# A change to a kernel

A Trainium2 kernel in raw Bass. Each change is traced through the code before it is run; then its result is given, and at the end why.

## The inputs

From the reference program:

~~~python
kernel_name = 'mk_seq_postln_d1_jaxref_r8_ef3ef9'
_drawn_inputs = setup_inputs
def setup_inputs(seed: int=0):
    np.random.seed(seed)
    _w = jnp.asarray
    def _L0_attn_setup():
        import jax, jax.numpy as jnp
        import numpy as np
        HIDDEN = 512
        NHQ = 32
        NHKV = 8
        HEAD_DIM = HIDDEN // NHQ
        THETA = 10000.0
        def _rope(x, theta_base):
            b, h, s, d = x.shape
            inv_freq = 1.0 / theta_base ** (jnp.arange(0, d, 2, dtype=jnp.float32)[:d // 2] / d)
            freqs = jnp.arange(s, dtype=jnp.float32)[:, None] * inv_freq[None, :]
            cos = jnp.cos(freqs).astype(x.dtype)
            sin = jnp.sin(freqs).astype(x.dtype)
            x1, x2 = (x[..., :d // 2], x[..., d // 2:])
            return jnp.concatenate([x1 * cos - x2 * sin, x2 * cos + x1 * sin], axis=-1)
        key = jax.random.key(seed)
        ks = jax.random.split(key, 5)
        std = 1.0 / np.sqrt(HIDDEN)
        x = jax.random.normal(ks[0], (2, 256, HIDDEN), dtype=jnp.float32)
        Wq = jax.random.normal(ks[1], (HIDDEN, HIDDEN), dtype=jnp.float32) * std
        Wk = jax.random.normal(ks[2], (HIDDEN, NHKV * HEAD_DIM), dtype=jnp.float32) * std
        Wv = jax.random.normal(ks[3], (HIDDEN, NHKV * HEAD_DIM), dtype=jnp.float32) * std
        Wo = jax.random.normal(ks[4], (HIDDEN, HIDDEN), dtype=jnp.float32) * std
        return {'x': x, 'Wq': Wq, 'Wk': Wk, 'Wv': Wv, 'Wo': Wo}
    _L0_attn_in = _L0_attn_setup()
    def _L0_ffn_setup():
        import jax, jax.numpy as jnp
        import numpy as np
        TOP_K = 2
        key = jax.random.key(seed)
        k0, k1, k2 = jax.random.split(key, 3)
        B, S, D, H, E = (4, 256, 512, 512, 8)
        sc = 1.0 / np.sqrt(D).astype(np.float32)
        x = jax.random.normal(k0, (B, S, D), dtype=jnp.float32)
        W_gate = jax.random.normal(k1, (D, E), dtype=jnp.float32) * sc
        b_gate = jnp.zeros((E,), dtype=jnp.float32)
        W_e = jax.random.normal(k2, (E, D, H), dtype=jnp.float32) * sc
        b_e = jnp.zeros((E, H), dtype=jnp.float32)
        return {'x': x, 'W_gate': W_gate, 'b_gate': b_gate, 'W_e': W_e, 'b_e': b_e}
    _L0_ffn_in = _L0_ffn_setup()
    _d = {'L0_attn_x': _L0_attn_in['x'], 'L0_attn_Wq': _L0_attn_in['Wq'], 'L0_attn_Wk': _L0_attn_in['Wk'], 'L0_attn_Wv': _L0_attn_in['Wv'], 'L0_attn_Wo': _L0_attn_in['Wo'], 'L0_ffn_W_gate': _L0_ffn_in['W_gate'], 'L0_ffn_b_gate': _L0_ffn_in['b_gate'], 'L0_ffn_W_e': _L0_ffn_in['W_e'], 'L0_ffn_b_e': _L0_ffn_in['b_e']}
    _x0 = _d['L0_attn_x']
    _d['L0_attn_x'] = jax.random.normal(jax.random.fold_in(jax.random.key(seed), 1), (2, 1024, 512), dtype=_x0.dtype)
    del _x0
    return _d
def setup_inputs(seed=0):
    import zlib
    import numpy as np
    out = dict(_drawn_inputs(seed))
    spreads = {'L0_ffn_b_gate': (0.0, 0.1), 'L0_ffn_b_e': (0.0, 0.1)}
    factors = {}
    for name, (base, spread) in spreads.items():
        noise = np.random.default_rng([zlib.crc32(name.encode()), seed]).standard_normal(out[name].shape)
        drawn = base * np.exp(spread * noise) if base else spread * noise
        out[name] = jnp.asarray(drawn.astype(out[name].dtype))
    for name, factor in factors.items():
        out[name] = (out[name] * factor).astype(out[name].dtype)
    return out
~~~

## The kernel

This version passes the check below. Parts that the changes do not touch are left out, as marked.

~~~python
from contextlib import ExitStack
import concourse.bass as bass
from concourse import mybir
# ... lines 4 to 9 stand in the diff
P = 128
B, S, D = 2, 1024, 512
T = B * S
HQ, HKV, DH = 32, 8, 16
G = HQ // HKV
HALF = DH // 2
E = 8
KC = D // P
QT = S // P
CH = 512
# ... lines 20 to 24 left out
QPART = [0, 0, 1, 0, 1, 2]
KPART = [0, 1, 0, 2, 1, 0]
ROWS = len(QPART) * DH
MROW = ROWS
RING = 3
LOADS = 13
# ... lines 31 to 36 stand in the diff
    return max(kb * P - half * CH, 0)
def q_col(h, q):
    return (q // CH * G + h) * CH + q % CH
def max_uses():
    uses = [[], []]
    for qt in range(QT):
        half, rem = qt // 4, qt % 4
# ... lines 44 to 72 left out
NUSE, NPRO = len(SEQ), len(PRO)
# ... lines 74 to 80 left out
def layer(nc, xT, x, wq, wk, wv, wo, wg, bg, we, be, cos, sin, ksin, out):
    ctx = ExitStack()
    with ctx:
        def sb(name, shape, dt):
            return ctx.enter_context(nc.sbuf_tensor(name, shape, dt))
        def sem(name):
# ... lines 87 to 92 stand in the diff
        q_ring = arena[:, 0:6144].bitcast(BF16).rearrange("p (r n) -> p r n", r=RING)
# ... lines 94 to 111 stand in the diff
        o_sb = sb("o_sb", [P, 2, CH], F32)
        rden = sb("rden", [P, 2, 16], F32)
        pmax = sb("pmax", [P, 16, 2], F32)
        nmax = sb("nmax", [P, 2, 16], F32)
        nres = sb("nres", [P, 2, 2, 16], F32)
        nparts = sb("nparts", [P, 2, 48], BF16)
# ... lines 118 to 145 stand in the diff
        w_loaded = sem("w_loaded")
        x_loaded = [sem(f"x_loaded{p}") for p in range(2)]
# ... lines 148 to 157 left out
        const_ready = sem("const_ready")
        const_step = sem("const_step")
# ... lines 160 to 173 left out
        attn_done = sem("attn_done")
# ... lines 175 to 195 stand in the diff
            return [(3 * p + u, p, u) for p in range(2) for u in range(3)]
        @block.sync
        def _(sp):
            for t, src in ((wq_sb, wq), (wk_sb, wk), (wv_sb, wv)):
                sp.dma_start(t[:, :, :], src.rearrange("(k p) n -> p k n", p=P)).then_inc(w_loaded, 16)
            for t, src in ((cos_sb, cos), (sin_sb, sin), (ksin_sb, ksin)):
                sp.dma_start(t[:, :], src).then_inc(w_loaded, 16)
            for c in range(NCHUNK):
                if c >= 2:
                    sp.wait_ge(v_ready, c - 1)
                sp.dma_start(x_ch[:, c % 2], xT[:, c * CH:(c + 1) * CH].rearrange("(k p) t -> p k t", p=P)
# ... lines 207 to 213 stand in the diff
                    rows = slice(g * DH, (g + 1) * DH)
                    src = q_parts[QPART[g], :, bass.ds(n * HALF, HALF)].rearrange("a d x h s -> a d (x h s)")
                    sp.dma_start(q_ring[rows, r], src).then_inc(loaded[r], 16)
                    sp.dma_start(k_ring[rows, r], k_parts[KPART[g], :, bass.ds(n * HALF, HALF)]).then_inc(loaded[r], 16)
                sp.dma_start(v_ring[:, r], v_all[:, bass.ds(n * QT * VW, QT * VW)]).then_inc(loaded[r], 16)
            def max_rows(n, r, mt_at, base):
                for half in range(2):
                    sp.wait_ge(sm_free, base + mt_at[half] + 1)
                    dst = q_ring[MROW:MROW + 3, r, half * G * CH:(half + 1) * G * CH].rearrange("k (c t) -> k c t", t=P)
                    sp.dma_start(dst, mt_sb[:, half, :]).then_inc(mrow_set[half], 16)
# ... lines 224 to 229 left out
            def unit(n, r, load):
                max_rows(n + 1, (r + 1) % RING, MT_AT, NPRO + n * NUSE)
                if load:
                    sp.wait_ge(pv_done, n * NSTEP + NSTEP + 3)
                    load_unit(n + RING, r)
            with sp.Fori(0, 4) as i:
                for k in range(RING):
                    unit(i * RING + k, k, True)
            unit(12, 0, True)
# ... lines 239 to 264 stand in the diff
                    U = b * 6 + u6
                    par = u6 % 2
# ... lines 267 to 269 left out
                    a = rope_t[:, par]
                    if u < 2:
                        pool.tensor_tensor(roped[:, par, 0], a[:, 0], a[:, 1], ALU.subtract)
                        pool.tensor_tensor(roped[:, par, 1], a[:, 2], a[:, 3], ALU.add).then_inc(rope_sum, 1)
                    else:
                        pool.tensor_tensor(roped[:, par, 0], a[:, 0], a[:, 1], ALU.add).then_inc(rope_sum, 1)
            def settle():
                pool.sem_inc(alone, 1)
# ... lines 278 to 296 left out
            def unit(n, with_max):
# ... lines 298 to 302 left out
                for s in range(NSTEP):
                    if s in DIAG:
# ... lines 305 to 307 left out
                        pool.affine_select(out=d, in_=d, compare_op=ALU.is_ge, fill=0.0, base=0,
                                           pattern=[[0, G], [1, P]], channel_multiplier=-1).then_inc(masked, 1)
# ... lines 310 to 313 left out
            with pool.Fori(0, (UNITS - 1) // RING) as i:
                for k in range(RING):
# ... lines 316 to 329 stand in the diff
            act.sem_inc(part1, 2)
            for p in range(2):
                act.sem_inc(stored[p], 16)
            act.sem_inc(exp_done, 2)
            act.sem_inc(o_kept, 2)
            def store_parts(b, p, u, par):
                s0 = p * CH
                for k in range(3):
                    for a in range(2):
                        if u < 2:
                            dst = q_parts[k, a, bass.ds(b * 64 + u * 32, 32), p].rearrange("r h s -> h r s")
                            src = parts[:, par, k, a, :]
                        else:
                            dst = k_parts[k, a, bass.ds(b * 64, 64), s0:s0 + CH]
# ... lines 344 to 350 stand in the diff
                    par = u6 % 2
                    w = 2 if u < 2 else 1
                    act.wait_ge(rope_sum, U + 1 + 2)
                    act.wait_ge(stored[par], (b * 3 + u6 // 2) * NPART + 16)
                    nc.scalar.activation(parts[:, par, 0, 0:w], roped[:, par, 0:w], ACT.Copy).then_inc(part0, 1)
                    if u == 2:
                        act.wait_ge(v_ready, b * 2 + p + 1)
                        dst = v_all[:, bass.ds(b * (HKV * QT * VW), HKV * QT * VW)].rearrange(
                            "p (j t c) -> p t j c", j=HKV, t=QT)[:, 4 * p:4 * p + 4, :, 0:DH]
                        for t in range(4):
                            src = sm[:, p, t * P:(t + 1) * P].rearrange("p (j c) -> p j c", c=DH)
                            ins = nc.scalar.activation(dst[:, t], src, ACT.Copy)
# ... lines 363 to 371 left out
            def unit(n, out_at):
                for s in range(NSTEP):
                    c0 = step_cols(s)
                    w = CH - c0
                    for hp in range(2):
                        act.wait_ge(st_ready, n * (2 * NSTEP) + 2 * s + hp + 1)
                        act.wait_ge(pv_done, n * NSTEP + s + 1)
                        nc.scalar.activation(probs[:, s % 3, 2 * hp:2 * hp + 2, 0:w], st[:, 2 * hp:2 * hp + 2, 0:w],
                                             ACT.Exp, scale=SCALE).then_inc(exp_done, 1)
# ... lines 381 to 387 left out
            with act.Fori(0, (UNITS - 1) // RING) as i:
# ... lines 389 to 411 stand in the diff
            dve.sem_inc(rope_sum, 2)
# ... lines 413 to 419 stand in the diff
                par = u6 % 2
                dve.wait_ge(proj_ready, U + 1)
                dve.wait_ge(rope_sum, U + 1)
                t = rope_t[:, par]
                s0 = p * CH
                c, si, ks = (m[:, s0:s0 + CH] for m in (cos_sb, sin_sb, ksin_sb))
# ... lines 426 to 469 left out
            def use_banks(n, seq, base, sent, own0):
                outs = 0
                for k, use in enumerate(seq):
# ... lines 473 to 485 left out
                    else:
# ... lines 487 to 492 left out
                        nc.vector.tensor_tensor(attn[:, bass.ds(slot, 256)].rearrange("p (q c) -> p q c", c=DH),
                                                o_t[:, :, 0:DH], rden[:, half, :].unsqueeze(2).to_broadcast([P, 16, DH]),
                                                ALU.mult).then_inc(sm_free, 1)
            dve.wait_ge(v_kept, NCHUNK + 2)
            use_banks(0, PRO, 0, None, 0)
            with dve.Fori(0, (UNITS - 1) // RING) as i:
                for k in range(RING):
                    n = i * RING + k
                    use_banks(n, SEQ, NPRO + n * NUSE, n + 1, n * 2)
# ... lines 502 to 557 stand in the diff
            pe.wait_ge(w_loaded, 96)
            with pe.Fori(0, B) as b:
                for p in range(2):
                    pe.wait_ge(x_loaded[p], b * 16 + 16)
                    for u in range(3):
                        pe.wait_ge(rope_mul, b * 6 + 3 * p + u + 1)
                        outs = [(st[:, 2 * u + a], wq_sb, (2 * u + a) * P) for a in range(2)] if u < 2 else [(ot[:, p], wk_sb, 0)]
                        for dst, w, col in outs:
                            for k in range(KC):
                                ins = nc.tensor.matmul(dst, w[:, k, col:col + P], x_ch[:, p, k], start=k == 0, stop=k == KC - 1)
# ... lines 568 to 625 left out
            def unit(n, r, i, seq, steps, next_loads):
                base = NPRO + n * NUSE
                if next_loads is not None:
                    pe.wait_ge(*next_loads)
                for s in range(NSTEP):
                    scores(n, r, s)
                    for k, use in steps[s]:
                        if use != ("mt", 1):
                            bank_use(use, k % 2, n, (r + 1) % RING, base + k, n * 2 + 2)
                    if s:
                        weigh(n, r, s - 1)
# ... lines 637 to 643 stand in the diff
            for k, use in enumerate(PRO):
                bank_use(use, k % 2, 0, 0, k, 0)
            with pe.Fori(0, (UNITS - 1) // RING) as i:
                for k in range(RING):
                    unit(i * RING + k, k, i, SEQ, SEQ_STEPS,
                         (loaded[(k + 1) % RING], (i + (k + 1) // RING) * (LOADS * 16) + LOADS * 16))
# ... lines 650 to 681 stand in the diff
    from concourse.bass_utils import run_bass_kernel_spmd
    x = np.asarray(L0_attn_x).reshape(T, D)
    wq = np.asarray(L0_attn_Wq).reshape(D, 2, 4, G, 2, HALF).transpose(0, 1, 4, 3, 2, 5).reshape(D, D)
    wk = np.asarray(L0_attn_Wk).reshape(D, HKV, 2, HALF).transpose(0, 2, 1, 3).reshape(D, HKV * DH)
    inv = (1.0 / np.float32(10000.0) ** (np.arange(0, DH, 2, dtype=np.float32) / np.float32(DH))).astype(np.float32)
    ang = np.tile((np.arange(S, dtype=np.float32)[:, None] * inv[None, :]).T, (P // HALF, 1))
# ... lines 688 to 698 left out
        args.append(nc.dram_tensor(name, a.shape, mybir.dt.from_np(a.dtype), kind="ExternalInput").ap())
# ... lines 700 to 703 left out
~~~

## The check

Each version is built for the chip and then run in the instruction-level simulator with its race detector on. The run must end, and the outputs must be finite and agree with the reference within bounds. A version can fail by a data race, a semaphore race, a deadlock, NaN or inf, wrong values, a read of memory that it has not written, or a refusal by the build. The simulator fills memory that was never written with NaN and refuses most reads of bytes that still belong to an earlier tile.

## Change 1, to the kernel above

~~~diff
--- before.py
+++ after.py
@@ -4,6 +4,7 @@
 F32 = mybir.dt.float32
 BF16 = mybir.dt.bfloat16
 U32 = mybir.dt.uint32
+I32 = mybir.dt.int32
 ALU = mybir.AluOpType
 ACT = mybir.ActivationFunctionType
 AX = mybir.AxisListType
@@ -31,6 +32,9 @@
 STEPS = [(0, kb) for kb in range(4)] + [(1, kb) for kb in range(8)]
 NSTEP = len(STEPS)
 DIAG = [s for s, (half, kb) in enumerate(STEPS) if kb * P >= half * CH]
+TILES = 2 * T // P + E - 1
+NT = T // P
+REG = T + P
 VW = 32
 def step_cols(s):
     half, kb = STEPS[s]
@@ -87,6 +91,8 @@
             return ctx.enter_context(nc.semaphore(name))
         q_parts = nc.dram_tensor("q_parts", [3, 2, UNITS * HALF, 2, G, CH], BF16, kind="Internal").ap()
         k_parts = nc.dram_tensor("k_parts", [3, 2, UNITS * HALF, S], BF16, kind="Internal").ap()
+        routed = nc.dram_tensor("routed", [E * REG, D], F32, kind="Internal").ap()
+        experts_out = nc.dram_tensor("experts_out", [TILES * P, D], F32, kind="Internal").ap()
         attn = sb("attn", [P, (UNITS + 1) * CH + P * 4], F32)
         x_ch = attn[:, 0:2 * KC * CH].rearrange("p (b k t) -> p b k t", b=2, k=KC)
         arena = sb("arena", [P, E * KC * D], F32)
@@ -94,18 +100,25 @@
         v_all = arena[:, 6144:10240]
         probs = arena[:, 10240:16384].rearrange("p (b h t) -> p b h t", b=3, h=G)
         we_sb = arena[:, :].rearrange("p (e k n) -> p e k n", e=E, k=KC)
+        early = sb("early", [P, 12288], F32)
+        wq_sb = early[:, 0:2048].rearrange("p (k n) -> p k n", k=KC)
+        wk_sb = early[:, 2048:2560].rearrange("p (k n) -> p k n", k=KC)
+        wv_sb = early[:, 2560:3072].rearrange("p (k n) -> p k n", k=KC)
+        cos_sb, sin_sb, ksin_sb = (early[:, 3072 + S * i:3072 + S * (i + 1)] for i in range(3))
+        resid = early[:, 6144:8192].rearrange("p (b a t) -> p b a t", b=2, a=2)
+        parts = early[:, 8192:11264].bitcast(BF16).rearrange("p (b k a t) -> p b k a t", b=2, k=3, a=2)
+        x1_all = early[:, 0:NT * D]
+        xs = early[:, 8192:9216].rearrange("p (b n) -> p b n", b=2)
+        xs_T = early[:, 9216:10240].rearrange("p (b k n) -> p b k n", b=2, k=KC)
+        y_b = early[:, 10240:11264].rearrange("p (b n) -> p b n", b=2)
+        y_r = early[:, 11264:12288].rearrange("p (b n) -> p b n", b=2)
+        be_sb = attn[:, 0:E * D]
+        got = attn[:, 4096:6144].rearrange("p (b k n) -> p b k n", b=2, k=2)
+        y_out = attn[:, 6144:7168].rearrange("p (b n) -> p b n", b=2)
         k_ring = sb("k_ring", [P, RING, S], BF16)
         v_ring = sb("v_ring", [P, RING, QT * VW], F32)
         rope_t = probs[:, 0:2]
         roped = probs[:, 2].rearrange("p (b a) t -> p b a t", b=2)
-        resid = sb("resid", [P, 2, 2, CH], F32)
-        parts = sb("parts", [P, 2, 3, 2, CH], BF16)
-        wq_sb = sb("wq_sb", [P, KC, D], F32)
-        wk_sb = sb("wk_sb", [P, KC, P], F32)
-        wv_sb = sb("wv_sb", [P, KC, P], F32)
-        cos_sb = sb("cos_sb", [P, S], F32)
-        sin_sb = sb("sin_sb", [P, S], F32)
-        ksin_sb = sb("ksin_sb", [P, S], F32)
         ident = sb("ident", [P, P], F32)
         identb = sb("identb", [P, P], BF16)
         mask = sb("mask", [P, G, P], BF16)
@@ -118,28 +131,50 @@
         mt_sb = sb("mt_sb", [48, 2, P], BF16)
         wo_sb = sb("wo_sb", [P, KC, D], F32)
         wg_sb = sb("wg_sb", [P, KC, E], F32)
-        be_sb = sb("be_sb", [1, E, D], F32)
         bg_sb = sb("bg_sb", [P, E], F32)
-        eidx = sb("eidx", [P, E], F32)
-        ones = sb("ones", [1, P], F32)
+        eidx = sb("eidx", [P, 2, E], F32)
+        eoff = sb("eoff", [P, E], F32)
+        before = sb("before", [P, P], BF16)
+        ones = sb("ones", [P, P], BF16)
+        zeros = sb("zeros", [P, D], F32)
         eps_sb = sb("eps_sb", [P, 1], F32)
-        a_tok = sb("a_tok", [P, D], F32)
+        a_tok = sb("a_tok", [P, 2, D], F32)
         a_T = sb("a_T", [P, KC, P], F32)
         x_T = sb("x_T", [P, KC, P], F32)
-        x_res = sb("x_res", [P, D], F32)
+        x_res = sb("x_res", [P, 2, D], F32)
         z = sb("z", [P, D], F32)
-        x1 = sb("x1", [P, D], F32)
-        act_e = sb("act_e", [P, 2, D], F32)
-        acc = sb("acc", [P, D], F32)
-        y_out = sb("y_out", [P, D], F32)
-        stat = sb("stat", [P, 2, 6], F32)
-        mv = sb("mv", [P, 2, 2], F32)
-        rstd = sb("rstd", [P, 2, 2], F32)
+        x1 = sb("x1", [P, 2, D], F32)
+        stat = sb("stat", [P, 6], F32)
+        mv = sb("mv", [P, 2], F32)
+        rstd = sb("rstd", [P, 2], F32)
         logit = sb("logit", [P, E], F32)
         top = sb("top", [P, 8], F32)
         topi = sb("topi", [P, 8], U32)
         topf = sb("topf", [P, 8], F32)
-        gate = sb("gate", [P, 2, E], F32)
+        hot = sb("hot", [P, 2, E], F32)
+        chosen = sb("chosen", [P, 2, E], BF16)
+        sofar = sb("sofar", [P, 2, E], BF16)
+        rank = sb("rank", [P, E], F32)
+        hrank = sb("hrank", [P, 2, E], F32)
+        posf = sb("posf", [P, 2], F32)
+        pos = sb("pos", [P, 2, 2], U32)
+        pos_all = sb("pos_all", [P, NT, 2], U32)
+        gpos = sb("gpos", [P, 2, 2], U32)
+        steps128 = sb("steps128", [P, E, NT], F32)
+        upto = sb("upto", [P, E, E], F32)
+        tnum = sb("tnum", [1, TILES, E], F32)
+        many = sb("many", [P, E, NT], F32)
+        ntile = sb("ntile", [P, E], F32)
+        cumw = sb("cumw", [P, E, E], F32)
+        cend = sb("cend", [P, E], F32)
+        shift = sb("shift", [P, E], F32)
+        hot_all = sb("hot_all", [P, NT * 2, E], F32)
+        posf_all = sb("posf_all", [P, NT * 2], F32)
+        past = sb("past", [1, TILES, E], F32)
+        pastn = sb("pastn", [1, TILES, E], F32)
+        te = sb("te", [1, 4, TILES], F32)
+        tab = sb("tab", [1, 2, TILES], I32)
+        padtab = sb("padtab", [1, E], I32)
         st = ctx.enter_context(nc.psum_tensor("st", [P, G, CH], F32))
         ot = ctx.enter_context(nc.psum_tensor("ot", [P, 2, CH], F32))
         sm = ctx.enter_context(nc.psum_tensor("sm", [P, 2, CH], F32))
@@ -175,21 +210,38 @@
         w3_loaded = sem("w3_loaded")
         we_loaded = sem("we_loaded")
         a_ready = sem("a_ready")
-        tr_ready = sem("tr_ready")
-        tr_kept = sem("tr_kept")
-        xr_loaded = sem("xr_loaded")
+        trA_ready = sem("trA_ready")
+        trA_kept = sem("trA_kept")
+        trX_ready = sem("trX_ready")
+        trX_kept = sem("trX_kept")
+        xr_loaded = [sem(f"xr_loaded{p}") for p in range(2)]
         y_ready = sem("y_ready")
+        z_done = sem("z_done")
         own3 = sem("own3")
         var_ready = sem("var_ready")
         std_ready = sem("std_ready")
         x1_ready = sem("x1_ready")
+        x1_kept = sem("x1_kept")
         logit_ready = sem("logit_ready")
-        gate_ready = sem("gate_ready")
+        chosen_ready = sem("chosen_ready")
+        rank_ready = sem("rank_ready")
+        pos_ready = sem("pos_ready")
+        sent = [sem(f"sent{p}") for p in range(2)]
+        count_ready = sem("count_ready")
+        tab_ready = sem("tab_ready")
+        padded = sem("padded")
+        xs_loaded = [sem(f"xs_loaded{p}") for p in range(2)]
+        xsT_ready = sem("xsT_ready")
+        xsT_kept = sem("xsT_kept")
         e_ready = sem("e_ready")
-        relu_done = sem("relu_done")
-        acc_done = sem("acc_done")
+        yb_done = sem("yb_done")
+        yr_done = sem("yr_done")
+        y_sent = [sem(f"y_sent{p}") for p in range(2)]
+        gpos_ready = sem("gpos_ready")
+        got_rows = [sem(f"got_rows{p}") for p in range(2)]
+        summed = sem("summed")
         y_done = sem("y_done")
-        y_stored = sem("y_stored")
+        y_stored = [sem(f"y_stored{p}") for p in range(2)]
         block = ctx.enter_context(nc.Block())
         NPART = 6 * 16
         def rope_units():
@@ -207,7 +259,6 @@
                              ).then_inc(x_loaded[c % 2], 16)
             sp.dma_start(wo_sb[:, :, :], wo.rearrange("(k p) n -> p k n", p=P)).then_inc(w3_loaded, 16)
             sp.dma_start(wg_sb[:, :, :], wg.rearrange("(k p) n -> p k n", p=P)).then_inc(w3_loaded, 16)
-            sp.dma_start(be_sb[:, :, :], be.rearrange("(a e) n -> a e n", a=1)).then_inc(w3_loaded, 16)
             sp.dma_start(bg_sb[:, :], bg.rearrange("(a e) -> a e", a=1).to_broadcast([P, E])).then_inc(w3_loaded, 16)
             def load_unit(n, r):
                 for g in range(len(QPART)):
@@ -239,26 +290,64 @@
             unit(13, 1, False)
             unit(14, 2, False)
             sp.wait_ge(attn_done, 1)
+            def load_resid(t, par):
+                sp.wait_ge(z_done, t + 1)
+                sp.dma_start(x_res[:, par], x[bass.ds(t * P, P), :]).then_inc(xr_loaded[par], 16)
+            for par in range(2):
+                load_resid(par, par)
             sp.dma_start(we_sb[:, :, :, :], we.rearrange("e (k p) n -> p e k n", p=P)).then_inc(we_loaded, 16)
-            with sp.Fori(0, T // P) as t:
-                sp.wait_ge(y_done, t + 1)
-                sp.dma_start(x_res[:, :], x[bass.ds(t * P, P), :]).then_inc(xr_loaded, 16)
-                sp.wait_ge(y_done, t + 2)
-                sp.dma_start(out[bass.ds(t * P, P), :], y_out[:, :]).then_inc(y_stored, 16)
-            sp.wait_ge(y_stored, 16 * (T // P) + 16)
+            with sp.Fori(1, NT // 2) as i:
+                for par in range(2):
+                    load_resid(i * 2 + par, par)
+            sp.wait_ge(a_ready, NT)
+            sp.dma_start(be_sb, be.rearrange("(a e) n -> a (e n)", a=1).to_broadcast([P, E * D])).then_inc(we_loaded, 16)
+            sp.wait_ge(tab_ready, 1)
+            for e in range(E):
+                row = sp.value_load(padtab[0:1, e:e + 1], min_val=e * REG, max_val=e * REG + T)
+                sp.dma_start(routed[bass.ds(row, P), :], zeros[:, :]).then_inc(padded, 16)
+            sp.wait_ge(padded, 16 * E)
+            for par in range(2):
+                sp.wait_ge(sent[par], 16 * NT)
+            def load_tile(k, par):
+                sp.wait_ge(xsT_ready, k + 1)
+                row = sp.value_load(tab[0:1, 1, bass.ds(k, 1)], min_val=0, max_val=(E - 1) * REG + T)
+                sp.dma_start(xs[:, par], routed[bass.ds(row, P), :]).then_inc(xs_loaded[par], 16)
+            with sp.Fori(0, TILES // 2) as i:
+                for par in range(2):
+                    load_tile(i * 2 + par, par)
+            load_tile(TILES - 1, 0)
+            with sp.Fori(0, NT // 2) as i:
+                for par in range(2):
+                    t = i * 2 + par
+                    sp.wait_ge(y_done, t + 1 + 1)
+                    sp.dma_start(out[bass.ds(t * P, P), :], y_out[:, par]).then_inc(y_stored[par], 16)
+            for par in range(2):
+                sp.wait_ge(y_stored[par], 16 * (NT // 2) + 16)
         @block.gpsimd
         def _(pool):
             pool.memset(ident[:, :], 0.0).then_inc(const_step, 1)
             pool.memset(identb[:, :], 0.0).then_inc(const_step, 1)
             pool.memset(mask[:, :, :], 0.0).then_inc(const_step, 1)
-            pool.wait_ge(const_step, 3)
+            pool.memset(before[:, :], 1.0).then_inc(const_step, 1)
+            pool.wait_ge(const_step, 5)
             for m in (ident, identb):
                 pool.affine_select(out=m[:, :], in_=m[:, :], compare_op=ALU.not_equal, fill=1.0, base=0,
                                    pattern=[[-1, P]], channel_multiplier=1).then_inc(const_ready, 1)
             pool.affine_select(out=mask[:, :, :], in_=mask[:, :, :], compare_op=ALU.is_ge, fill=MASKED,
                                base=0, pattern=[[0, G], [-1, P]], channel_multiplier=1).then_inc(const_ready, 1)
             pool.memset(v_all[:, :], 1.0).then_inc(const_ready, 1)
-            pool.iota(eidx[:, :], pattern=[[1, E]], base=0, channel_multiplier=0,
+            pool.affine_select(out=before[:, :], in_=before[:, :], compare_op=ALU.is_ge, fill=0.0, base=-1,
+                               pattern=[[1, P]], channel_multiplier=-1).then_inc(const_ready, 1)
+            pool.iota(eidx[:, :, :], pattern=[[0, 2], [1, E]], base=0, channel_multiplier=0,
+                      allow_small_or_imprecise_dtypes=True).then_inc(const_ready, 1)
+            pool.iota(eoff[:, :], pattern=[[REG, E]], base=0, channel_multiplier=0,
+                      allow_small_or_imprecise_dtypes=True).then_inc(const_ready, 1)
+            pool.iota(steps128[:, :, :], pattern=[[0, E], [P, NT]], base=0, channel_multiplier=0,
+                      allow_small_or_imprecise_dtypes=True).then_inc(const_ready, 1)
+            pool.affine_select(out=upto[:, :, :], in_=upto[:, :, :], compare_op=ALU.is_ge, fill=0.0, base=0,
+                               pattern=[[1, E], [-1, E]], channel_multiplier=0).then_inc(const_ready, 1)
+            pool.wait_ge(const_ready, 15)
+            pool.iota(tnum[:, :, :], pattern=[[1, TILES], [0, E]], base=0, channel_multiplier=0,
                       allow_small_or_imprecise_dtypes=True).then_inc(const_ready, 1)
             with pool.Fori(0, B) as b:
                 for u6, p, u in rope_units():
@@ -316,14 +405,43 @@
                     unit(i * RING + k, True)
             unit(UNITS - 1, False)
             pool.wait_ge(attn_done, 1)
-            with pool.Fori(0, B) as b:
-                with pool.Fori(0, QT) as qt:
-                    t = b * QT + qt
-                    pool.wait_ge(y_done, t + 1)
+            pool.sem_inc(trA_ready, 2)
+            pool.sem_inc(x1_kept, 2)
+            def gather_attn(t, par):
+                pool.wait_ge(trA_ready, t + 1)
+                settle()
+                start = CH + (t // QT) * (HKV * CH) + (t % QT) * 64 if isinstance(t, int) else (
+                    CH + (t // QT) * (HKV * CH - QT * 64) + t * 64)
+                src = attn[:, bass.ds(start, HKV * CH)].rearrange("p (j c) -> p j c", c=CH)
+                pool.tensor_copy(a_tok[:, par].rearrange("p (j c) -> p j c", c=64), src[:, :, 0:64]
+                                 ).then_inc(a_ready, 1)
+            def send_rows(t, par):
+                pool.wait_ge(pos_ready, t + 1)
+                settle()
+                for k in range(2):
+                    pool.indirect_dma_start(routed[:, :], bass.IndirectOffsetOnAxis(ap=pos[:, par, k:k + 1], axis=0),
+                                            x1[:, par, :], None).then_inc(sent[par], 16)
+                pool.wait_ge(sent[par], (t // 2) * 32 + 32)
+                settle()
+                pool.tensor_copy(x1_all[:, bass.ds(t * D, D)], x1[:, par, :]).then_inc(x1_kept, 1)
+            gather_attn(0, 0)
+            with pool.Fori(0, NT // 2 - 1) as i:
+                for par in range(2):
+                    gather_attn(i * 2 + par + 1, 1 - par)
+                    send_rows(i * 2 + par, par)
+            gather_attn(NT - 1, 1)
+            send_rows(NT - 2, 0)
+            send_rows(NT - 1, 1)
+            for par in range(2):
+                pool.wait_ge(y_sent[par], 16 * ((TILES + 1 - par) // 2) + 16)
+            with pool.Fori(0, NT // 2) as i:
+                for par in range(2):
+                    pool.wait_ge(gpos_ready, i * 2 + par + 1)
                     settle()
-                    src = attn[:, bass.ds(CH + b * (HKV * CH) + qt * 64, HKV * CH)].rearrange("p (j c) -> p j c", c=CH)
-                    pool.tensor_copy(a_tok[:, :].rearrange("p (j c) -> p j c", c=64), src[:, :, 0:64]
-                                     ).then_inc(a_ready, 1)
+                    for k in range(2):
+                        pool.indirect_dma_start(got[:, par, k, :], None, experts_out[:, :],
+                                                bass.IndirectOffsetOnAxis(ap=gpos[:, par, k:k + 1], axis=0)
+                                                ).then_inc(got_rows[par], 16)
         @block.scalar
         def _(act):
             act.sem_inc(part0, 2)
@@ -344,7 +462,7 @@
                             src = parts[a * 64:(a + 1) * 64, par, k, 0, :]
                         act.dma_start(dst, src).then_inc(stored[par], 16)
             act.sem_inc(v_kept, 2)
-            act.wait_ge(const_ready, 9)
+            act.wait_ge(const_ready, 16)
             with act.Fori(0, B) as b:
                 for u6, p, u in rope_units():
                     U = b * 6 + u6
@@ -389,23 +507,46 @@
                 for k in range(RING):
                     unit(i * RING + k, OT_B)
             unit(UNITS - 1, LAST_B)
-            with act.Fori(0, T // P) as t:
-                for which, dst in enumerate((a_T, x_T)):
-                    act.wait_ge(tr_ready, t * 2 + which + 1)
-                    nc.scalar.activation(dst[:, :, :].rearrange("p k n -> p (k n)"), sm[:, 0], ACT.Copy).then_inc(tr_kept, 1)
-                    if which == 0:
-                        act.wait_ge(var_ready, t * 2 + 1)
-                        nc.scalar.activation(rstd[:, 0, 0:1], mv[:, 0, 1:2], ACT.Sqrt, bias=eps_sb[:, 0:1]
-                                             ).then_inc(std_ready, 1)
-                act.wait_ge(gate_ready, t + 1)
-                for e in range(E):
-                    act.wait_ge(e_ready, t * E + e + 1)
-                    act.wait_ge(acc_done, t * E + e + 1)
-                    nc.scalar.activation(act_e[:, e % 2], st[:, e % 4], ACT.Relu, scale=gate[:, 0, e:e + 1]
-                                         ).then_inc(relu_done, 1)
-                act.wait_ge(var_ready, t * 2 + 2)
-                nc.scalar.activation(rstd[:, 1, 0:1], mv[:, 1, 1:2], ACT.Sqrt, bias=eps_sb[:, 0:1]
-                                     ).then_inc(std_ready, 1)
+            def turn_attn(t):
+                act.wait_ge(trA_ready, t + 1 + 2)
+                nc.scalar.activation(a_T[:, :, :].rearrange("p k n -> p (k n)"), st[:, 0], ACT.Copy).then_inc(trA_kept, 1)
+            def turn_x1(t):
+                act.wait_ge(trX_ready, t + 1)
+                nc.scalar.activation(x_T[:, :, :].rearrange("p k n -> p (k n)"), st[:, 1], ACT.Copy).then_inc(trX_kept, 1)
+            def std(t):
+                act.wait_ge(var_ready, t + 1)
+                nc.scalar.activation(rstd[:, 0:1], mv[:, 1:2], ACT.Sqrt, bias=eps_sb[:, 0:1]).then_inc(std_ready, 1)
+            turn_attn(0)
+            std(0)
+            with act.Fori(0, NT - 1) as t:
+                turn_attn(t + 1)
+                turn_x1(t)
+                std(t + 1)
+            turn_x1(NT - 1)
+            act.sem_inc(xsT_ready, 2)
+            act.sem_inc(e_ready, 2)
+            act.sem_inc(yb_done, 2)
+            act.sem_inc(yr_done, 2)
+            for p in range(2):
+                act.sem_inc(y_sent[p], 16)
+            def turn_tile(k, par):
+                act.wait_ge(xsT_ready, k + 1 + 2)
+                act.wait_ge(e_ready, k + 1)
+                nc.scalar.activation(xs_T[:, par].rearrange("p k n -> p (k n)"), st[:, par], ACT.Copy).then_inc(xsT_kept, 1)
+            def send_tile(k, par):
+                act.wait_ge(yb_done, k + 1 + 2)
+                act.wait_ge(y_sent[par], (k // 2) * 16 + 16)
+                nc.scalar.activation(y_r[:, par], y_b[:, par], ACT.Relu, scale=0.5).then_inc(yr_done, 1)
+                act.wait_ge(yr_done, k + 1 + 2)
+                act.dma_start(experts_out[bass.ds(k * P, P), :], y_r[:, par]).then_inc(y_sent[par], 16)
+            turn_tile(0, 0)
+            with act.Fori(0, TILES // 2) as i:
+                for par in range(2):
+                    turn_tile(i * 2 + par + 1, 1 - par)
+                    send_tile(i * 2 + par, par)
+            send_tile(TILES - 1, 0)
+            with act.Fori(NT, 2 * NT) as t:
+                std(t)
         @block.vector
         def _(dve):
             dve.sem_inc(rope_mul, 3)
@@ -413,7 +554,10 @@
             dve.sem_inc(res0, 2)
             nc.vector.memset(k_ring[MROW:P, :, :], 1.0).then_inc(const_ready, 1)
             nc.vector.memset(o_sb[:, :, :], 1.0).then_inc(const_ready, 1)
+            nc.vector.memset(upto[:, :, :], 1.0).then_inc(const_step, 1)
             nc.vector.memset(ones[:, :], 1.0).then_inc(const_ready, 1)
+            nc.vector.memset(zeros[:, :], 0.0).then_inc(const_ready, 1)
+            nc.vector.memset(sofar[:, :, :], 0.0).then_inc(const_ready, 1)
             nc.vector.memset(eps_sb[:, :], EPS).then_inc(const_ready, 1)
             def products(b, u6, p, u):
                 U = b * 6 + u6
@@ -502,56 +646,132 @@
             use_banks(UNITS - 1, SEQ_LAST + [("ot", 1, 0)], NPRO + (UNITS - 1) * NUSE, None, (UNITS - 1) * 2)
             dve.wait_ge(sm_free, NPRO + (UNITS - 1) * NUSE + len(SEQ_LAST) + 1)
             dve.sem_inc(attn_done, 1)
-            dve.sem_inc(y_done, 1)
-            dve.sem_inc(y_stored, 16)
-            dve.sem_inc(relu_done, 4)
-            dve.sem_inc(acc_done, 2)
-            dve.wait_ge(w3_loaded, 64)
-            OWN = 12
-            def normed(t, which, dst, own):
-                nc.vector.bn_stats(stat[:, which], z[:, :]).then_inc(own3, 1)
+            dve.sem_inc(z_done, 2)
+            dve.wait_ge(w3_loaded, 48)
+            def normed(t, src, dst, own):
+                nc.vector.bn_stats(stat[:, :], src).then_inc(own3, 1)
                 dve.wait_ge(own3, own + 1)
                 dve.sem_inc(alone, 1)
-                nc.vector.bn_aggr(mv[:, which], stat[:, which]).then_inc(var_ready, 1)
-                dve.wait_ge(std_ready, t * 2 + which + 1)
-                nc.vector.reciprocal(rstd[:, which, 1:2], rstd[:, which, 0:1]).then_inc(own3, 1)
+                nc.vector.bn_aggr(mv[:, :], stat[:, :]).then_inc(var_ready, 1)
+                dve.wait_ge(std_ready, t + 1)
+                nc.vector.reciprocal(rstd[:, 1:2], rstd[:, 0:1]).then_inc(own3, 1)
                 dve.wait_ge(own3, own + 2)
-                return nc.vector.tensor_scalar(dst[:, :], z[:, :], mv[:, which, 0:1], rstd[:, which, 1:2],
-                                               ALU.subtract, ALU.mult)
-            with dve.Fori(0, T // P) as t:
-                o = t * OWN
+                return nc.vector.tensor_scalar(dst, src, mv[:, 0:1], rstd[:, 1:2], ALU.subtract, ALU.mult)
+            def norm_tile(t, par, own):
                 dve.wait_ge(y_ready, t + 1)
-                dve.wait_ge(xr_loaded, t * 16 + 16)
-                nc.vector.tensor_tensor(z[:, :], sm[:, 1], x_res[:, :], ALU.add).then_inc(own3, 1)
-                dve.wait_ge(own3, o + 1)
-                normed(t, 0, x1, o + 1).then_inc(x1_ready, 1)
+                dve.wait_ge(xr_loaded[par], (t // 2) * 16 + 16)
+                nc.vector.tensor_tensor(z[:, :], st[:, 2 + par], x_res[:, par], ALU.add).then_inc(z_done, 1)
+                dve.wait_ge(z_done, t + 1 + 2)
+                dve.wait_ge(x1_kept, t + 1)
+                normed(t, z[:, :], x1[:, par], own).then_inc(x1_ready, 1)
+            def route_tile(t, par, own):
                 dve.wait_ge(logit_ready, t + 1)
-                nc.vector.tensor_tensor(logit[:, :], ot[:, 0, 0:E], bg_sb[:, :], ALU.add).then_inc(own3, 1)
-                dve.wait_ge(own3, o + 4)
+                nc.vector.tensor_tensor(logit[:, :], ot[:, par, 0:E], bg_sb[:, :], ALU.add).then_inc(own3, 1)
+                dve.wait_ge(own3, own + 1)
                 dve.sem_inc(alone, 1)
                 nc.vector.max(top[:, :], logit[:, :]).then_inc(own3, 1)
-                dve.wait_ge(own3, o + 5)
+                dve.wait_ge(own3, own + 2)
                 dve.sem_inc(alone, 1)
                 nc.vector.max_index(topi[:, :], top[:, :], logit[:, :]).then_inc(own3, 1)
-                dve.wait_ge(own3, o + 6)
+                dve.wait_ge(own3, own + 3)
                 nc.vector.tensor_copy(topf[:, :], topi[:, :]).then_inc(own3, 1)
-                dve.wait_ge(own3, o + 7)
-                nc.vector.tensor_scalar(gate[:, 1, :], eidx[:, :], topf[:, 0:1], 0.5, ALU.is_equal, ALU.mult).then_inc(own3, 1)
-                nc.vector.tensor_scalar(logit[:, :], eidx[:, :], topf[:, 1:2], 0.5, ALU.is_equal, ALU.mult).then_inc(own3, 1)
-                dve.wait_ge(own3, o + 9)
-                nc.vector.tensor_tensor(gate[:, 0, :], gate[:, 1, :], logit[:, :], ALU.add).then_inc(gate_ready, 1)
-                for e in range(E):
-                    dve.wait_ge(relu_done, t * E + e + 1 + 4)
-                    if e == 0:
-                        nc.vector.tensor_copy(acc[:, :], act_e[:, 0]).then_inc(acc_done, 1)
-                    else:
-                        dve.wait_ge(acc_done, t * E + e + 2)
-                        nc.vector.tensor_tensor(acc[:, :], acc[:, :], act_e[:, e % 2], ALU.add).then_inc(acc_done, 1)
-                dve.wait_ge(acc_done, t * E + E + 2)
-                nc.vector.tensor_tensor(z[:, :], x1[:, :], acc[:, :], ALU.add).then_inc(own3, 1)
-                dve.wait_ge(own3, o + 10)
-                dve.wait_ge(y_stored, t * 16 + 16)
-                normed(t, 1, y_out, o + 10).then_inc(y_done, 1)
+                dve.wait_ge(own3, own + 4)
+                nc.vector.tensor_tensor(hot[:, :, :], eidx[:, :, :], topf[:, 0:2].unsqueeze(2).to_broadcast([P, 2, E]),
+                                        ALU.is_equal).then_inc(own3, 1)
+                dve.wait_ge(own3, own + 5)
+                nc.vector.tensor_tensor(chosen[:, par], hot[:, 0], hot[:, 1], ALU.add).then_inc(chosen_ready, 1)
+                dve.wait_ge(chosen_ready, t + 1)
+                nc.vector.tensor_tensor(sofar[:, 1 - par], sofar[:, par], chosen[:, par], ALU.add).then_inc(own3, 1)
+                dve.wait_ge(rank_ready, t + 1)
+                nc.vector.tensor_tensor(rank[:, :], sm[:, par, 0:E], eoff[:, :], ALU.add).then_inc(own3, 1)
+                dve.wait_ge(own3, own + 7)
+                nc.vector.tensor_tensor(hrank[:, :, :], hot[:, :, :], rank[:, :].unsqueeze(1).to_broadcast([P, 2, E]),
+                                        ALU.mult).then_inc(own3, 1)
+                dve.wait_ge(own3, own + 8)
+                nc.vector.tensor_reduce(posf[:, :], hrank[:, :, :], AX.X, ALU.add).then_inc(own3, 1)
+                dve.wait_ge(own3, own + 9)
+                nc.vector.tensor_copy(pos[:, par], posf[:, :]).then_inc(pos_ready, 1)
+                nc.vector.tensor_copy(posf_all[:, bass.ds(t * 2, 2)], posf[:, :])
+                nc.vector.tensor_copy(hot_all[:, bass.ds(t * 2, 2)], hot[:, :, :]).then_inc(own3, 1)
+            norm_tile(0, 0, 0)
+            with dve.Fori(0, NT // 2 - 1) as i:
+                for par in range(2):
+                    t = i * 2 + par
+                    norm_tile(t + 1, 1 - par, t * 12 + 2)
+                    route_tile(t, par, t * 12 + 4)
+            t = NT - 2
+            norm_tile(t + 1, 1, t * 12 + 2)
+            route_tile(t, 0, t * 12 + 4)
+            route_tile(t + 1, 1, t * 12 + 14)
+            own = NT * 12
+            def step(ins):
+                nonlocal own
+                ins.then_inc(own3, 1)
+                own += 1
+                dve.wait_ge(own3, own)
+            dve.wait_ge(count_ready, 1)
+            cnt = sm[:, 0, 0:E]
+            step(nc.vector.tensor_tensor(padtab[:, :], cnt[0:1], eoff[0:1, :], ALU.add))
+            step(nc.vector.tensor_tensor(many[:, :, :], cnt.unsqueeze(2).to_broadcast([P, E, NT]), steps128[:, :, :], ALU.is_gt))
+            step(nc.vector.tensor_reduce(ntile[:, :], many[:, :, :], AX.X, ALU.add))
+            step(nc.vector.tensor_tensor(cumw[:, :, :], ntile[:, :].unsqueeze(1).to_broadcast([P, E, E]), upto[:, :, :], ALU.mult))
+            step(nc.vector.tensor_reduce(cend[:, :], cumw[:, :, :], AX.X, ALU.add))
+            step(nc.vector.tensor_tensor(past[:, :, :], cend[0:1, :].unsqueeze(1).to_broadcast([1, TILES, E]), tnum[:, :, :], ALU.is_le))
+            step(nc.vector.tensor_reduce(te[:, 0], past[:, :, :], AX.X, ALU.add))
+            step(nc.vector.tensor_tensor(pastn[:, :, :], past[:, :, :], ntile[0:1, :].unsqueeze(1).to_broadcast([1, TILES, E]), ALU.mult))
+            step(nc.vector.tensor_reduce(te[:, 1], pastn[:, :, :], AX.X, ALU.add))
+            step(nc.vector.tensor_scalar(te[:, 2], te[:, 0], float(E), None, ALU.is_lt))
+            step(nc.vector.tensor_tensor(te[:, 3], tnum[:, :, 0], te[:, 1], ALU.subtract))
+            step(nc.vector.tensor_scalar(te[:, 3], te[:, 3], float(P), None, ALU.mult))
+            step(nc.vector.tensor_scalar(te[:, 1], te[:, 0], float(REG), None, ALU.mult))
+            step(nc.vector.tensor_tensor(te[:, 3], te[:, 3], te[:, 1], ALU.add))
+            step(nc.vector.tensor_tensor(tab[:, 1], te[:, 3], te[:, 2], ALU.mult))
+            step(nc.vector.tensor_tensor(tab[:, 0], te[:, 0], te[:, 2], ALU.mult))
+            dve.sem_inc(tab_ready, 1)
+            step(nc.vector.tensor_tensor(shift[:, :], cend[:, :], ntile[:, :], ALU.subtract))
+            step(nc.vector.tensor_scalar(shift[:, :], shift[:, :], float(P), None, ALU.mult))
+            step(nc.vector.tensor_tensor(shift[:, :], shift[:, :], eoff[:, :], ALU.subtract))
+            step(nc.vector.tensor_tensor(hot_all[:, :, :], hot_all[:, :, :],
+                                         shift[:, :].unsqueeze(1).to_broadcast([P, NT * 2, E]), ALU.mult))
+            posn = many[:, 0:4].rearrange("p a b -> p (a b)")[:, 0:NT * 2]
+            step(nc.vector.tensor_reduce(posn, hot_all[:, :, :], AX.X, ALU.add))
+            step(nc.vector.tensor_tensor(posf_all[:, :], posf_all[:, :], posn, ALU.add))
+            step(nc.vector.tensor_copy(pos_all[:, :, :].rearrange("p t k -> p (t k)"), posf_all[:, :]))
+            dve.wait_ge(we_loaded, 32)
+            def add_bias(k, par):
+                e = dve.value_load(tab[0:1, 0, bass.ds(k, 1)], min_val=0, max_val=E - 1)
+                dve.wait_ge(e_ready, k + 1 + 2)
+                dve.wait_ge(yr_done, k + 1)
+                nc.vector.tensor_tensor(y_b[:, par], sm[:, par], be_sb[:, bass.ds(e * D, D)], ALU.add).then_inc(yb_done, 1)
+            with dve.Fori(0, TILES // 2) as i:
+                for par in range(2):
+                    add_bias(i * 2 + par, par)
+            add_bias(TILES - 1, 0)
+            dve.wait_ge(x1_kept, NT + 2)
+            dve.sem_inc(summed, 2)
+            dve.sem_inc(y_done, 1)
+            for p in range(2):
+                dve.sem_inc(y_stored[p], 16)
+            def rows_of(t, par):
+                nc.vector.tensor_copy(gpos[:, par:par + 1], pos_all[:, bass.ds(t, 1)]).then_inc(gpos_ready, 1)
+            def finish(t, par):
+                o = own + t * 3
+                dve.wait_ge(got_rows[par], (t // 2) * 32 + 32)
+                dve.wait_ge(y_done, t + 1)
+                nc.vector.tensor_tensor(z[:, :], got[:, par, 0], got[:, par, 1], ALU.add).then_inc(own3, 1)
+                dve.wait_ge(own3, o + 1)
+                nc.vector.tensor_tensor(z[:, :], z[:, :], x1_all[:, bass.ds(t * D, D)], ALU.add).then_inc(summed, 1)
+                dve.wait_ge(summed, t + 1 + 2)
+                dve.wait_ge(y_stored[par], (t // 2) * 16 + 16)
+                normed(t + NT, z[:, :], y_out[:, par], o + 1).then_inc(y_done, 1)
+            for par in range(2):
+                rows_of(par, par)
+            with dve.Fori(0, NT // 2 - 1) as i:
+                for par in range(2):
+                    finish(i * 2 + par, par)
+                    rows_of(i * 2 + par + 2, par)
+            for par in range(2):
+                finish(NT - 2 + par, par)
         @block.tensor
         def _(pe):
             pe.sem_inc(pv_done, 3)
@@ -637,7 +857,7 @@
                 weigh(n, r, NSTEP - 1)
                 if ("mt", 1) in seq:
                     bank_use(("mt", 1), MT_AT[1] % 2, n, (r + 1) % RING, base + MT_AT[1], n * 2 + 2)
-            pe.wait_ge(const_ready, 9)
+            pe.wait_ge(const_ready, 16)
             pe.wait_ge(rope_mul, NCHUNK * 3 + 3)
             pe.wait_ge(v_kept, NCHUNK + 2)
             pe.wait_ge(loaded[0], LOADS * 16)
@@ -650,32 +870,65 @@
             unit(UNITS - 1, 0, None, SEQ_LAST, LAST_STEPS, None)
             k = len(SEQ_LAST)
             bank_use(("ot", 1, 0), k % 2, UNITS - 1, 0, NPRO + (UNITS - 1) * NUSE + k, 0)
-            pe.wait_ge(w3_loaded, 64)
+            pe.wait_ge(w3_loaded, 48)
             pe.wait_ge(attn_done, 1)
-            pe.wait_ge(we_loaded, 16)
-            with pe.Fori(0, T // P) as t:
+            def turn_attn(t, par):
                 pe.wait_ge(a_ready, t + 1)
                 for k in range(KC):
-                    ins = nc.tensor.transpose(sm[:, 0, k * P:(k + 1) * P], a_tok[:, k * P:(k + 1) * P], ident[:, :])
-                ins.then_inc(tr_ready, 1)
-                pe.wait_ge(tr_kept, t * 2 + 1)
+                    ins = nc.tensor.transpose(st[:, 0, k * P:(k + 1) * P], a_tok[:, par, k * P:(k + 1) * P], ident[:, :])
+                ins.then_inc(trA_ready, 1)
+            def project(t, par):
+                pe.wait_ge(trA_kept, t + 1)
+                pe.wait_ge(z_done, t + 1)
                 for k in range(KC):
-                    ins = nc.tensor.matmul(sm[:, 1], a_T[:, k], wo_sb[:, k], start=k == 0, stop=k == KC - 1)
+                    ins = nc.tensor.matmul(st[:, 2 + par], a_T[:, k], wo_sb[:, k], start=k == 0, stop=k == KC - 1)
                 ins.then_inc(y_ready, 1)
+            def tile(t, par, more):
+                if more:
+                    turn_attn(t + 1, 1 - par)
                 pe.wait_ge(x1_ready, t + 1)
                 for k in range(KC):
-                    ins = nc.tensor.transpose(sm[:, 0, k * P:(k + 1) * P], x1[:, k * P:(k + 1) * P], ident[:, :])
-                ins.then_inc(tr_ready, 1)
-                pe.wait_ge(tr_kept, t * 2 + 2)
+                    ins = nc.tensor.transpose(st[:, 1, k * P:(k + 1) * P], x1[:, par, k * P:(k + 1) * P], ident[:, :])
+                ins.then_inc(trX_ready, 1)
+                if more:
+                    project(t + 1, 1 - par)
+                pe.wait_ge(trX_kept, t + 1)
                 for k in range(KC):
-                    ins = nc.tensor.matmul(ot[:, 0, 0:E], x_T[:, k], wg_sb[:, k], start=k == 0, stop=k == KC - 1)
+                    ins = nc.tensor.matmul(ot[:, par, 0:E], x_T[:, k], wg_sb[:, k], start=k == 0, stop=k == KC - 1)
                 ins.then_inc(logit_ready, 1)
-                for e in range(E):
-                    pe.wait_ge(relu_done, t * E + e + 1)
-                    nc.tensor.matmul(st[:, e % 4], ones[:, :], be_sb[:, e, :], start=True, stop=False)
-                    for k in range(KC):
-                        ins = nc.tensor.matmul(st[:, e % 4], x_T[:, k], we_sb[:, e, k], start=False, stop=k == KC - 1)
-                    ins.then_inc(e_ready, 1)
+                pe.wait_ge(chosen_ready, t + 1)
+                nc.tensor.matmul(sm[:, par, 0:E], before[:, :], chosen[:, par], start=True, stop=False)
+                nc.tensor.matmul(sm[:, par, 0:E], ones[:, :], sofar[:, par], start=False, stop=True).then_inc(rank_ready, 1)
+            turn_attn(0, 0)
+            project(0, 0)
+            with pe.Fori(0, NT // 2 - 1) as i:
+                for par in range(2):
+                    tile(i * 2 + par, par, True)
+            tile(NT - 2, 0, True)
+            tile(NT - 1, 1, False)
+            pe.wait_ge(own3, NT * 12)
+            nc.tensor.matmul(sm[:, 0, 0:E], ones[:, :], sofar[:, 0], start=True, stop=True).then_inc(count_ready, 1)
+            pe.wait_ge(we_loaded, 32)
+            pe.wait_ge(tab_ready, 1)
+            def turn_tile(k, par):
+                pe.wait_ge(xs_loaded[par], (k // 2) * 16 + 16)
+                for c in range(KC):
+                    ins = nc.tensor.transpose(st[:, par, c * P:(c + 1) * P], xs[:, par, c * P:(c + 1) * P], ident[:, :])
+                ins.then_inc(xsT_ready, 1)
+            def expert(k, par):
+                e = pe.value_load(tab[0:1, 0, bass.ds(k, 1)], min_val=0, max_val=E - 1)
+                pe.wait_ge(xsT_kept, k + 1)
+                pe.wait_ge(yb_done, k + 1)
+                for c in range(KC):
+                    ins = nc.tensor.matmul(sm[:, par], xs_T[:, par, c], arena[:, bass.ds(e * (KC * D) + c * D, D)],
+                                           start=c == 0, stop=c == KC - 1)
+                ins.then_inc(e_ready, 1)
+            turn_tile(0, 0)
+            with pe.Fori(0, TILES // 2) as i:
+                for par in range(2):
+                    turn_tile(i * 2 + par + 1, 1 - par)
+                    expert(i * 2 + par, par)
+            expert(TILES - 1, 0)
 def kernel(L0_attn_x, L0_attn_Wq, L0_attn_Wk, L0_attn_Wv, L0_attn_Wo, L0_ffn_W_gate, L0_ffn_b_gate, L0_ffn_W_e, L0_ffn_b_e):
     import numpy as np
     import concourse.bacc as bacc
~~~

### Trace

1. Hunks in order.
 - `I32`, `TILES`, `NT`, `REG` are added: TILES = 32+7 = 39, NT = 16, REG = 2176.
 - DRAM tensors `routed` and `experts_out` are added.
 - `early` holds the projection weights, then `x1_all`, `xs`, `xs_T`, `y_b`, `y_r`. `attn` also holds `be_sb`, `got`, `y_out`.
 - New SBUF routing tensors and new semaphores appear.
 - SP: residual loads, bias load, zero padding, tile loads, stores.
 - Pool: constants, attention gather, row scatter, row gather.
 - ACT: copies, square roots, Relu and tile send.
 - DVE: norm, route, table, bias, finish.
 - PE: pipelined projection, gate, rank, experts.

2. Space, in bytes per partition. `attn` 36864 (taking UNITS as B*HKV = 16), `arena` 65536 and `early` 49152 make 151552. Rings 9216, ident/identb/mask 1792, `o_sb` to `nparts` 4928, and `mt_sb` 512 give 168000. `wo_sb` and `wg_sb` give 176320. The small constants with `zeros` give about 179012. `a_tok`, `a_T`, `x_T`, `x_res`, `z`, `x1` give 197444. Routing tensors up to `padtab` add 8056, for 205500. The Trainium skill's SBUF page leaves about 208 KiB, 212992. The margin is above 7 KiB, so it fits.

3. Constants. `const_step`: Pool 4 + DVE `upto` 1 = 5, as waited. `const_ready`: Pool ident, identb, mask, v_all, before, eidx, eoff, steps128, upto = 9; DVE k_ring, o_sb, ones, zeros, sofar, eps = 6. That makes 15 for the Pool wait, and `tnum` makes 16 for ACT and PE. `w3_loaded` has three loads left, 48.

4. Does an `early` or `attn` alias overwrite live data? `x1_all` covers words 0:8192, first written after `attn_done`, when projection data is dead. `xs`, `xs_T`, `y_b`, `y_r` start at 8192 and are disjoint. `be_sb` is loaded after `sp.wait_ge(a_ready, NT)`, so all 16 gathers have read `attn`. `got` comes later still. The largest gather slice starts at 5056 and ends at 9152 of 9216. For t=8 the expression gives 512+3584+512 = 4608, which is batch 1. Disjoint in time.

5. Attention transposes. `trA_ready` is preset to 2 by Pool before its first gather, which precedes PE's first increment. `gather_attn(2)` waits 3, transpose 0, so `a_tok[0]` is free. PE rewrites `st[:, 0]` for t+1 only after `project(t)` waited `trA_kept, t + 1`. ACT overwrites `a_T` on the transpose of t+1, issued behind the matmuls of t; the skill's TensorE page says matmuls complete in program order. `project(2)` waits `z_done` 3 = 2 preset + tile 0, so bank `st[:, 2]` has been read.

6. `x1`. `norm_tile(2)` waits `x1_kept` 3, so tile 0 was scattered and copied by Pool. PE's read of x1(0) precedes `logit_ready`, which `route_tile(0)` waited for. `pos[:, 0]` is rewritten in `route_tile(2)`, after that same `x1_kept` wait. Closed.

7. `own3` counts. Norm adds 2; route adds logit, max, index, topf, hot, sofar, rank, hrank, posf, hot_all = 10. `norm_tile(0)` gives 2. At t=0 norm starts at 2, route at 4 and ends at 14. At t=13 the end is 13*12+14 = 170. Then norm(15) at 170, route(14) 172→182, route(15) 182→192 = NT*12, PE's wait. `posf_all` has no increment, but precedes the counted `hot_all` copy in DVE's strict FIFO, whose count is waited for.

8. Rank values. `before` keeps 1 where j-p-1 >= 0, an exclusive prefix. `sofar` per partition stays at most 16, exact in bf16; PSUM sums are fp32. `sofar[:, 1-par]` at t was last read by PE at t-1, followed by DVE's `rank_ready` wait. After t=15 the total is in slot 0, which the count matmul reads. PE's `chosen_ready` wait protects the `chosen` write. The start flag on each rank group clears a bank holding no other open group.

9. Can the stages block each other? DVE norm(t+1) precedes route(t). PE runs turn(t+1), x1 transpose(t), project(t+1), gate(t); ACT runs turn(t+1), x1 copy(t), sqrt(t+1). At t=0 all follow. Norm(2) needs Pool's send(0), which needs route(0), earlier on DVE. At the end, `tile(15)` issues nothing further ahead. No cycle.

10. Tables. `upto` gives inclusive `cend`. `past` counts finished experts, empty ones included. Row = e*REG + (k-start)*128; unused tiles give e=0, row 0. The maximum number of nonempty tiles is 31+8 = 39. Padding rows cnt..cnt+127 fit a region of T+P and cover each partial tile; for row 0 they also cover an empty expert 0. Are loads of unwritten rows possible? `padded` 128 and each `sent` 256 (8 tiles × 32) are waited first. Closed.

11. Padding against scatter. Tiles 14 and 15 may still be scattering when SP writes zeros. Scattered rows have rank below cnt, pads start at cnt, so bytes differ. The two scatters of one tile also hit distinct experts. How the detector bounds an indirect access is not printed.

12. Final positions: `(cend-ntile)*128 - eoff` times one-hot plus `e*REG+rank` gives start*128+rank. `posn` takes 32 of 64 words of dead `many`. `tab_ready` rises only after both rows' waited steps.

13. Expert pipeline. `load_tile(2)` waits `xsT_ready` 3, transpose 0. ACT copy k waits `e_ready, k+1`, expert k-2. PE turn(2) follows expert(0), which waited for copy 0, so `st[:, 0]` is free. Expert k waits `yb_done, k+1`, bias k-2. Bias k waits `yr_done, k+1`, Relu k-2. Could presets mix with real counts? ACT raises `xsT_ready`, `e_ready`, `yb_done` in that order; PE's first transpose needs a load gated on the first, and expert(0) needs `yb_done`. Ordered. `sm[:, 0]` counts are read before `tab_ready`, which PE waits for.

14. Return path. Slot 0 has 20 sends, 336; slot 1 has 19, 320, matching Pool's waits. `gpos` and `got` for t+2 follow `finish(t)`, which waited `got_rows`. `finish` adds 3 to `own3`, matching `own + t*3`. ACT square roots 16..31 match `normed(t + NT)`. Store waits end at 144 = 16+8*16. `x1_all` is covered by `x1_kept` 18. Relu with scale 0.5 equals the earlier gate weighting.

15. Weighing. No counted wait falls short and no slot is reused early. The riskiest access is the scatter into `routed` beside zero padding, closed by disjoint rows and `sp.wait_ge(sent[par], 16 * NT)` before any read. Residual risk lies in floor division of loop expressions and indirect accesses, which printed lines cannot settle. The forecast is a pass.

Verdict before the run: it passes the check (chance of passing: 79 in 100).

### Result

The version passed the check.

## Why change 1 passed

A near version failed with a data race:

~~~text
RaceCondition: Single-core race (core 0)
WRITE(z) without proper synchronization with prior op READ(z) which is DVE instruction #1133, but this WRITE is only synchronized with DVE instructions through #1132.
Prior Instruction I-3492 : DVE TensorScalarPtr wait:S[own3]>=R[DVE_tmp_3489] out=[dt.float32@attn_set+6144:[[9216, 128], [1, 512]]] in=[dt.float32@z_set:[[512, 128], [1, 512]], dt.float32@mv_set:[[2, 128], [1, 1]], dt.float32@rstd_set+1:[[2, 128], [1, 1]]] op0=AluOpType.subtract reverse0=False op1=AluOpType.mult reverse1=False apply_transpose=False is_tensor_scalar_addr=False is_scalar_tensor_tensor=False is_tensor_tensor_scan=False negate_second_output=False  update:S[y_done]++1
[cut]
~~~

From that version to this one (the hunks that bear on the fault; 8 others are left out):

~~~diff
--- before.py
+++ after.py
@@ -318,5 +320,5 @@
                 for par in range(2):
                     t = i * 2 + par
-                    sp.wait_ge(y_done, t + 1)
+                    sp.wait_ge(y_done, t + 1 + 1)
                     sp.dma_start(out[bass.ds(t * P, P), :], y_out[:, par]).then_inc(y_stored[par], 16)
             for par in range(2):
@@ -739,5 +748,7 @@
                     add_bias(i * 2 + par, par)
             add_bias(TILES - 1, 0)
+            dve.wait_ge(x1_kept, NT + 2)
             dve.sem_inc(summed, 2)
+            dve.sem_inc(y_done, 1)
             for p in range(2):
                 dve.sem_inc(y_stored[p], 16)
@@ -747,4 +758,5 @@
                 o = own + t * 3
                 dve.wait_ge(got_rows[par], (t // 2) * 32 + 32)
+                dve.wait_ge(y_done, t + 1)
                 nc.vector.tensor_tensor(z[:, :], got[:, par, 0], got[:, par, 1], ALU.add).then_inc(own3, 1)
                 dve.wait_ge(own3, o + 1)
~~~

The easiest place to break was the single scratch tile `z` in the last loop. `finish(t)` ends with a normalise that reads `z`, writes `y_out[:, par]` and increments `y_done`. The next `finish` begins by overwriting `z` with the sum of the two `got` halves.

The line that keeps this right is `dve.wait_ge(y_done, t + 1)`, with the preset `dve.sem_inc(y_done, 1)`. `finish(0)` needs 1, which the preset gives. `finish(1)` needs 2, so normalise 0 is complete. `finish(15)` needs 16. The SP store wait became `t + 1 + 1` to allow for the preset.

The near version lacked both of these DVE lines. It also lacked `dve.wait_ge(x1_kept, NT + 2)`, which guards the reads of `x1_all` and not `z`. Its message names the prior read as a DVE subtract and multiply that reads `z`, writes `attn_set+6144` (that is `y_out`) and updates `y_done`. The write was covered only through #1132, one instruction short of #1133. The writer is cut from the message; it is likely the next `finish`'s first add. The rule comes from the message: the checker wants synchronization with the earlier read for a write after a read, even on one engine.

In the earlier loop, `norm_tile(t + 1)` is covered through `y_ready`, since PE issues `project(t + 1)` after waiting `x1_ready, t + 1`.

On a chip. No chip run of this version is shown, and a pass in the simulator leaves that open.

The trace in hindsight. The forecast was right. Recounted and correct: 205500 bytes, the `own3` path 170, 182, 192, the 39 tiles, and the waits 336, 320, 144 and 18.

The outcome rested on steps 5 to 7, 13 and 14, the semaphore counts. Step 14 came closest to the real risk but listed `got_rows`, `own3` and the stores, and left out `z` and `dve.wait_ge(y_done, t + 1)`. So step 15's "no slot is reused early" had not been tested for `z` in either loop; it holds.

The result settles, for the simulator, step 11's doubt on indirect bounds and step 15's on floor division. Step 2 assumed UNITS = 16, whose definition is left out.

To carry over. When a loop reuses a single-buffered scratch tile on one engine, find for its first write the wait that covers the previous trip's last reader. If a preset is added to that semaphore, recount every other waiter, as with the SP store wait here.
